# A change to a kernel

A Trainium2 kernel in raw Bass. Each change is traced through the code before it is run; then its result is given, and at the end why.

## The inputs

From the reference program:

~~~python
kernel_name = 'mk_vit_tower_d1_tok_img768_r4_67b490'
~~~

The reference program's inputs, by name, type and shape:

~~~text
x: float32 [64, 3, 128, 128]
L0_tok_conv_w: float32 [192, 3, 16, 16]
L0_tok_conv_b: float32 [192]
L0_tok_wq: float32 [192, 192]
L0_tok_bq: float32 [192]
L0_tok_wk: float32 [192, 192]
L0_tok_bk: float32 [192]
L0_tok_wv: float32 [192, 192]
L0_tok_bv: float32 [192]
L0_tok_wo: float32 [192, 192]
L0_tok_bo: float32 [192]
L0_attn_ln_gamma: float32 [192]
L0_attn_ln_beta: float32 [192]
L0_attn_uv_W: float32 [192, 896]
L0_attn_uv_b: float32 [896]
L0_attn_gamma_qk: float32 [2, 128]
L0_attn_beta_qk: float32 [2, 128]
L0_attn_w_rel: float32 [255]
L0_attn_o_W: float32 [384, 192]
L0_attn_o_b: float32 [192]
L0_ffn_Wr: float32 [8, 192]
L0_ffn_W1: float32 [8, 768, 192]
L0_ffn_b1: float32 [8, 768]
L0_ffn_W2: float32 [8, 192, 768]
L0_ffn_b2: float32 [8, 192]
L0_ffn_sW1: float32 [768, 192]
L0_ffn_sb1: float32 [768]
L0_ffn_sW2: float32 [192, 768]
L0_ffn_sb2: float32 [192]
~~~

## The kernel

This version passes the check below. Parts that the changes do not touch are left out, as marked.

~~~python
import math
from contextlib import ExitStack
import concourse.bass as bass
from concourse import mybir
F32 = mybir.dt.float32
F32R = mybir.dt.float32r
I32 = mybir.dt.int32
U32 = mybir.dt.uint32
ALU = mybir.AluOpType
ACT = mybir.ActivationFunctionType
AX = mybir.AxisListType
P = 128
B, CH, IMG, PATCH = 64, 3, 128, 16
EMB, HEADS = 192, 12
L = (IMG // PATCH) ** 2
T = B * L
HD = EMB // HEADS
PAIRS = HEADS // 2
GT = 512
G = T // GT
SUB = GT // P
NT = T // P
KP = CH * PATCH * PATCH // P
# ... lines 24 to 26 left out
REST = 97
E_GAU, S_GAU = 384, 128
EC = E_GAU // P
NE, TOPK = 8, 2
HID = 4 * EMB
HK = HID // P
SLOT = 2 * P
SLOTS = (T * TOPK) // SLOT + NE - 1
ROW = EMB + 2
# ... lines 36 to 39 left out
HT, HS = GT // 2, SUB // 2
REGION = T
PIECE = REGION // G
BATCHES = ((0, NT - 2 * SUB), (NT - 2 * SUB, NT))
BT = NT - 2 * SUB
HALVES = 2 * G
HP = HK // 2
MIXED = 6
def declare(nc):
    shapes = dict(
        patches=[G, P, KP, GT], w_conv=[P, KP, EMB], b_conv=[P, 2], w_qkv=[P, 3, 3 * EMB],
        head_mask=[P, 2], w_o=[HC + 1, 2, EMB], w_uv=[P, 3, WUV], ln_gamma=[P, 3], ln_beta=[P, 2, REST],
        qk_gain=[P, 2, 2], qk_shift=[P, 2, 2], rope=[P, 2, L], rel_bias=[P, P], w_gau=[P, EC, EMB],
        b_gau=[1, EMB], w_route=[P, 2, NE], w1=[NE, P, 3, HID], w2=[P, NE, HK, EMB], b2=[1, NE * EMB],
        ws1=[P, 3, HID], ws2=[P, HK, EMB], bs2=[1, EMB], consts=[P, 2 * P + 2 * NE + SLOTS + 2],
    )
    d = {k: nc.dram_tensor(k, s, F32, kind="ExternalInput").ap() for k, s in shapes.items()}
    d["pad_rows"] = nc.dram_tensor("pad_rows", [PIECE, ROW], F32, kind="ExternalInput").ap()
    d["token_ids"] = nc.dram_tensor("token_ids", [P, NT], F32, kind="ExternalInput").ap()
    d["out"] = nc.dram_tensor("out", [T + SLOT, EMB], F32, kind="ExternalOutput").ap()
    d["x3t"] = nc.dram_tensor("x3t", [G, P, 2, GT], F32, kind="Internal").ap()
    d["h2"] = nc.dram_tensor("h2_of_groups", [G, P, SUB, EMB], F32, kind="Internal").ap()
    d["slot_rows"] = nc.dram_tensor("slot_rows", [NE * REGION + SLOT, ROW], F32, kind="Internal").ap()
# ... lines 63 to 68 left out
class Floor:
    def __init__(self, nc, at):
        self.nc, self.at = nc, at
    def __call__(self, name, shape, dt=F32):
        t = self.nc.alloc_sbuf_tensor_at(name, shape, dt, offset=self.at)
        self.at += -(-4 * math.prod(shape[1:]) // 32) * 32
        return t
def flat(t):
    return t[:].rearrange("p a b -> p (a b)") if len(t.shape) == 3 else t[:].rearrange("p a b c -> p (a b c)")
class Packed:
    def __init__(self, sb, name, cols):
# ... lines 80 to 82 left out
        self.rest = sb(name + "_rest", [REST, cols], F32R)
# ... lines 84 to 91 left out
def round_weights(act, w, raw, done):
    act.activation(w.hi[:], raw[0], ACT.Copy).then_inc(done, 1)
    act.activation(w.both[:], raw[1], ACT.Copy).then_inc(done, 1)
    act.activation(w.rest[:], raw[2][0:REST], ACT.Copy).then_inc(done, 1)
def rest_of_weights(dve, w, raw, rounded, done):
    dve.wait_ge(rounded, 1)
    dve.tensor_tensor(w.lo[:], raw[0], w.hi[:].bitcast(F32), ALU.subtract).then_inc(done, 1)
    dve.wait_ge(rounded, 3)
    dve.tensor_tensor(w.rest[0:TAIL], raw[2][0:TAIL], w.rest[0:TAIL].bitcast(F32), ALU.subtract).then_inc(done, 1)
    dve.tensor_tensor(w.rest[REST - 1:REST], raw[2][REST - 1:REST], w.rest[REST - 1:REST].bitcast(F32), ALU.subtract).then_inc(done, 1)
def build_program(nc, d):
    with ExitStack() as whole:
        psum = whole.enter_context(nc.psum_tensor("psum", [P, 8, 512], F32))
        tower(nc, d, whole, psum)
def tower(nc, d, scope, psum):
    def sem(name):
        return scope.enter_context(nc.semaphore(name))
    kept = Floor(nc, -(-nc.sbuf_base // 32) * 32)
    w2_flat = kept("w2_sb", [P, NT * ROW + KP * GT])
    w2 = w2_flat[:, 0:NE * HK * EMB].rearrange("p (e c n) -> p e c n", c=HK, n=EMB)
# ... lines 112 to 118 stand in the diff
    experts_iota = consts[:, 2 * P:2 * P + NE]
    region_starts = consts[:, 2 * P + NE:2 * P + 2 * NE]
    slot_starts = consts[:, 2 * P + 2 * NE:2 * P + 2 * NE + SLOTS + 1]
    not_bias_hi = consts[:, 2 * P + 2 * NE + SLOTS + 1:2 * P + 2 * NE + SLOTS + 2]
    b_conv = kept("b_conv_sb", [P, 2])
    head_mask = kept("head_mask_sb", [P, 2])
    gamma = kept("gamma_sb", [P, 3])
    qk_gain = kept("qk_gain_sb", [P, 2, 2])
    qk_shift = kept("qk_shift_sb", [P, 2, 2])
# ... lines 128 to 136 left out
    ones_at = kept.at
    rope = kept("rope_sb", [P, 2, L])
    conv_at = kept.at
# ... lines 140 to 143 left out
    qkv_at = kept.at
    w_qkv = Packed(kept, "w_qkv", 3 * EMB)
    tok = Packed(kept, "tok", GT)
    qk_at = kept.at
# ... lines 148 to 151 left out
    softmax_at = kept.at
# ... lines 153 to 157 left out
    att_end = kept.at
# ... lines 159 to 162 left out
    uv_end = kept.at
# ... lines 164 to 170 left out
    beta = h1_plus[:].rearrange("p s e -> p (s e)")[:, 0:2 * REST].rearrange("p (j r) -> p j r", r=REST)
# ... lines 172 to 180 left out
    h2 = kept("h2", [P, SUB, EMB])
    x3 = kept("x3", [P, SUB, EMB])
    x3_t = gated[:, 0:2]
    end_at = kept.at
    ones = Floor(nc, ones_at)("ones", [P, P])
    after_conv = Floor(nc, conv_at)
    ws1 = Packed(after_conv, "ws1", HID)
    xs_t = Packed(after_conv, "xs_t", HT)
    y_slot_at = after_conv.at
    x3_in = after_conv("x3_in", [P, 2, HT])
    out_rows = after_conv("out_rows", [P, 2, HS, EMB])
    y_slot = Floor(nc, y_slot_at)("y_slot", [P, 2, 2, EMB])
    assert after_conv.at <= qkv_at
    after_qkv = Floor(nc, qkv_at)
    h_t_at = after_qkv.at
    hs_hi = after_qkv("hs_hi", [P, HK, HT], F32R)
    hs_lo = after_qkv("hs_lo", [P, HK, HT], F32R)
    h_t = Floor(nc, h_t_at)("h_t", [P, 2, HK, SLOT])
    bs2 = after_qkv("bs2_sb", [P, EMB])
    rows_f = after_qkv("rows_f", [P, TOPK, NT])
    rows = after_qkv("rows", [P, TOPK, NT], U32)
    gate = after_qkv("gate", [P, 3, NT])
# ... lines 203 to 205 left out
    slot_expert = after_qkv("slot_expert", [1, SLOTS + 1], I32)
    slot_row_f = after_qkv("slot_row_f", [1, SLOTS + 1])
    slot_row = after_qkv("slot_row", [1, SLOTS + 1], I32)
    padded_i = after_qkv("padded_i", [1, NE], I32)
    padded = after_qkv("padded", [1, NE])
    ends = after_qkv("ends", [1, 2, NE])
    jump = after_qkv("jump", [1, NE])
    tokens = after_qkv("tokens", [P, 2], U32)
    assert after_qkv.at <= qk_at
# ... lines 215 to 221 stand in the diff
    mask = after_scores("mask", [P, BT, NE])
    place = after_scores("place", [P, BT, NE])
    x_slot = Floor(nc, x_slot_at)("x_slot", [P, 2, 2, ROW])
    top = after_scores("top", [P, TOPK, BT])
    at_expert = after_scores("at_expert", [P, BT])
    gap = after_scores("gap", [P, BT])
# ... lines 228 to 234 stand in the diff
    RANKS = 4
    PARTS = ((0, BT // 2), (BT // 2, BT), (BT, NT))
    def of_expert(e, i, n=P):
        return w1[0:n, 4 * HID * e + HID * i:4 * HID * e + HID * (i + 1)]
    def hs_bank(n):
        return (2, 3)[n % 2] if n < HP * MIXED else (2, 3, 6, 7)[n % 4]
    def ys_bank(m):
        return (0, 1)[m % 2] if m < HS * MIXED else (0, 1, 5)[m % 3]
    def before(bank, n):
        return max((m + 1 for m in range(n) if bank(m) == bank(n)), default=0)
# ... lines 245 to 251 left out
    pads_in, ws1_in, ws2_in, bs2_in = sem("pads_in"), sem("ws1_in"), sem("ws2_in"), sem("bs2_in")
# ... lines 253 to 267 left out
    probs_t_act, probs_t_dve = sem("probs_t_act"), sem("probs_t_dve")
    inv_ready, att_ready, att_t_ready, h1_ready = sem("inv_ready"), sem("att_ready"), sem("att_t_ready"), sem("h1_ready")
    stat_step, var1_ready, coef_step, coef1_ready = sem("stat_step"), sem("var1_ready"), sem("coef_step"), sem("coef1_ready")
    xn_ready, h1_plus_act, h1_plus_ready = sem("xn_ready"), sem("h1_plus_act"), sem("h1_plus_ready")
    tanh_ready, silu_ready = sem("tanh_ready"), sem("silu_ready")
    rope_1_ready, rope_2_half, rope_2_ready, rope_ready = sem("rope_1_ready"), sem("rope_2_half"), sem("rope_2_ready"), sem("rope_ready")
    biased_ready, kern_ready, gated_ready = sem("biased_ready"), sem("kern_ready"), sem("gated_ready")
    h2_ready, var2_ready, coef2_ready, x3_ready, x3_t_ready = sem("h2_ready"), sem("var2_ready"), sem("coef2_ready"), sem("x3_ready"), sem("x3_t_ready")
    logits_read, coef2_step = sem("logits_read"), sem("coef2_step")
    dve_passed, pe_passed = sem("dve_passed"), sem("pe_passed")
    h2_kept, x3_kept, x3_t_kept = sem("h2_kept"), sem("x3_kept"), sem("x3_t_kept")
    x3t_in, b2_in, w2_in, h2_loaded = sem("x3t_in"), sem("b2_in"), sem("w2_in"), sem("h2_loaded")
    shared_hi, shared_lo, one_rows_copied, bias_scaled = sem("shared_hi"), sem("shared_lo"), sem("one_rows_copied"), sem("bias_scaled")
    x_hi, x_lo, hs_done, hs_hi_ready, hs_lo_ready = sem("x_hi"), sem("x_lo"), sem("hs_done"), sem("hs_hi_ready"), sem("hs_lo_ready")
    ys_done, h2_plus, shared_ready, out_stored = sem("ys_done"), sem("h2_plus"), sem("shared_ready"), sem("out_stored")
    ones_ready, mask_ready, ranks_done, route_step = sem("ones_ready"), sem("mask_ready"), sem("ranks_done"), sem("route_step")
    ranks_read = sem("ranks_read")
    gates_ready = sem("gates_ready")
    gap_ready, gap_exp, table_ready = sem("gap_ready"), sem("gap_exp"), sem("table_ready")
    rows_ready, gate_set, base_set = sem("rows_ready"), sem("gate_set"), sem("base_set")
    sent = [[sem(f"sent{q}_{k}") for k in range(TOPK)] for q in range(len(PARTS))]
    meta_ready = sem("meta_ready")
    x_slot_in = [sem("x_slot_in0"), sem("x_slot_in1")]
    x_turned, x_t_hi, x_t_lo = sem("x_turned"), sem("x_t_hi"), sem("x_t_lo")
    w1_main_in, w1_tail_in, w1_hi, w1_lo = sem("w1_main_in"), sem("w1_tail_in"), sem("w1_hi"), sem("w1_lo")
    w1_by_act, w1_by_dve = sem("w1_by_act"), sem("w1_by_dve")
# ... lines 294 to 300 stand in the diff
    w_conv_raw = probs[:].rearrange("p s a h k -> p (s a h k)")[:, 0:KP * EMB].rearrange("p (c n) -> p c n", n=EMB)
    patch_weights = [(w_conv_raw, d["w_conv"]), (b_conv, d["b_conv"])]
    qkv_weights = [(t, d["w_qkv"][:, i]) for i, t in enumerate(qkv_raw)]
    weights = [(t, d["w_uv"][:, i]) for i, t in enumerate(uv_raw)]
    weights += [
        (head_mask, d["head_mask"]),
        (w_o, d["w_o"]), (gamma, d["ln_gamma"]), (beta, d["ln_beta"]),
        (qk_gain, d["qk_gain"]), (qk_shift, d["qk_shift"]), (rope, d["rope"]), (rel_bias, d["rel_bias"]),
        (w_gau, d["w_gau"]), (w_route, d["w_route"]), (consts, d["consts"]),
# ... lines 310 to 328 left out
    def v_dest(half, i):
        t = v_ones[64 * i:64 * i + 64, 2 * half:2 * half + 2, :, i, :]
        return t.rearrange("p s a (h e) -> p (s a) h e", e=VH)[:, :, :, 0:HD]
    def v_src(half, i):
        t = psum[64 * i:64 * i + 64, half, 0:2 * EMB]
# ... lines 334 to 347 left out
    def _(sp):
# ... lines 349 to 360 left out
        def store_h2(g):
            sp.wait_ge(h2_ready, 2 * g + 2)
            sp.dma_start(d["h2"][bass.ds(g, 1)].rearrange("a p s e -> p (a s) e"), h2[:]).then_inc(h2_kept, 16)
# ... lines 364 to 369 left out
        def fill_pads(g):
            regions = d["slot_rows"][0:NE * REGION, :].rearrange("(e p) w -> e p w", p=REGION)
            piece = regions[:, bass.ds(PIECE * g, PIECE), :].rearrange("e (a p) w -> a e (p w)", a=16)
            pads = d["pad_rows"].rearrange("(a p) w -> a (p w)", a=16).unsqueeze(1).broadcast_to([16, NE, PIECE // 16 * ROW])
# ... lines 374 to 388 left out
        fill_pads(G - 1)
        def load_x3(h):
            g, half = h // 2, h % 2
            sp.wait_ge(x3_t_kept, 32 * g + 32)
            t = slice(HT * half, HT * half + HT)
            for j, n in ((0, P), (1, TAIL)):
                sp.dma_start(x3_in[0:n, j, :], d["x3t"][g, 0:n, j, t]).then_inc(x3t_in, 16)
        def load_h2(h):
            g, half = h // 2, h % 2
            sp.wait_ge(h2_kept, 16 * g + 16)
            least(sp, out_stored, 16 * (h - 1))
            sp.dma_start(out_rows[:, half], d["h2"][g, :, HS * half:HS * half + HS, :]).then_inc(h2_loaded, 16)
# ... lines 401 to 417 stand in the diff
        sp.wait_ge(patches_split, KP * G)
        for i, t in enumerate(ws1_raw):
            sp.dma_start(t, d["ws1"][:, i]).then_inc(ws1_in, 16)
        store_h2(G - 3)
        sp.wait_ge(chunk_done, KP * G)
        load_x3(0)
        load_h2(0)
# ... lines 425 to 438 stand in the diff
                sp.wait_ge(x_lo, 2 * h + 2)
                load_x3(h + 1)
# ... lines 441 to 449 stand in the diff
                sp.wait_ge(part[k], 16 * (b - a))
        sp.wait_ge(table_ready, 1)
        load(0, 0)
        load(1, 1)
        with sp.Fori(0, (SLOTS - 1) // 2) as i:
            sp.wait_ge(x_turned, 2 * i + 1)
            sp.wait_ge(meta_ready, 2 * i + 1)
            load(2 * i + 2, 0)
# ... lines 458 to 460 left out
        sp.wait_ge(out_stored, 16 * HALVES)
    @block.gpsimd
    def _(pool):
# ... lines 464 to 472 left out
        for n, (of, value) in enumerate(((slice(TAIL, REST), 0.0), (slice(TAIL, TAIL + 1), 1.0), (slice(REST - 1, REST), 1.0))):
# ... lines 474 to 523 left out
        def load_w2(experts):
            for e in experts:
                pool.dma_start(w2[:, e], d["w2"][:, e]).then_inc(w2_in, 16)
# ... lines 527 to 540 left out
        for n, (tile, value) in enumerate(((ones[:], 1.0), (x3_in[TAIL:REST, 1, :], 0.0), (x3_in[TAIL:TAIL + 1, 1, :], 1.0),
                                           (x3_in[REST - 1:REST, 1, :], 1.0))):
# ... lines 543 to 554 left out
        send(1, 0, 2)
        all_sent(0, 0)
        put_gates(0, 1)
        send(0, 1, 3)
        all_sent(1, 0)
        put_gates(1, 1)
        send(1, 1, 4)
        pool.wait_ge(x3_kept, 16 * G)
        pool.wait_ge(rows_ready, 2)
# ... lines 564 to 572 stand in the diff
        put_gates(2, 1)
        send(2, 1, 6)
# ... lines 575 to 581 stand in the diff
            apart(pool, pool_passed)
            pool.tensor_copy(meta[:, bass.ds(s, 1)].rearrange("p a j w -> p (a j) w"), x_slot[:, par, :, EMB:ROW]).then_inc(meta_ready, 1)
        def add_rows(s, par, half):
            take_meta(s + 1, 1 - par, half + par)
            pool.wait_ge(meta_ready, s + 1)
            least(pool, added, 32 * s)
            for j in range(2):
                apart(pool, pool_passed)
                pool.tensor_copy(tokens[:, j:j + 1], meta[:, bass.ds(s, 1), j, 1]).then_inc(tokens_ready, 1)
# ... lines 591 to 600 left out
    def _(act):
        def round_patches(g, chunks=(0, KP)):
            least(act, patches_in, 16 * g)
            for c in range(*chunks):
# ... lines 605 to 607 left out
                act.activation(patch_hi[:, c % RING, :], patches[:, c, :], ACT.Copy).then_inc(patches_rounded, 1)
# ... lines 609 to 617 left out
        def q_a_out(g):
            least(act, scores_done, SUB * g)
            act.wait_ge(qk_done, 3 * g + 1)
            for h in range(2):
                act.activation(q_a[:, :, h, :], images(psum[:, 2, :]), ACT.Copy, scale=head_mask[:, h:h + 1]).then_inc(qk_by_act, 1)
        def k_out(g):
            act.wait_ge(qk_done, 3 * g + 2)
            for a in range(2):
                act.activation(k_b[32 * a:32 * a + 32, a, :], psum[64 + 32 * a:96 + 32 * a, 3, :], ACT.Copy).then_inc(qk_by_act, 1)
            act.wait_ge(qk_done, 3 * g + 3)
            for a in range(2):
                act.activation(k_a[32 * a:32 * a + 32, a, :], psum[32 * a:32 * a + 32, 4, :], ACT.Copy).then_inc(qk_by_act, 1)
        def v_out(g, half):
            least(act, pv_done, SUB * g)
            act.wait_ge(v_done, 2 * g + half + 1)
            for i in range(2):
                act.activation(v_dest(half, i), v_src(half, i), ACT.Copy).then_inc(v_ready, 1)
# ... lines 635 to 638 left out
        def probs_t_out(g, s):
            act.wait_ge(probs_turned, SUB * g + s + 1)
            least(act, pv_done, SUB * g + s - 1)
            act.activation(probs_t[:, s % 2, 0:3, :], psum[:, score_banks(s), 0:384], ACT.Copy).then_inc(probs_t_act, 1)
        def att_t_out(g, s):
            act.wait_ge(att_turned, SUB * g + s + 1)
            least(act, proj_done, SUB * g + s - 1)
            act.activation(att_t[0:HC, s % 2, :, :].rearrange("p h (i q) -> p i h q", i=2),
                           psum[0:HC, 5, 0:2 * P].rearrange("p (i h q) -> p i h q", i=2, h=2), ACT.Copy)\
               .then_inc(att_t_ready, 1)
        def h1_out(g, s):
# ... lines 650 to 652 left out
            act.activation(h1[:, s, :], psum[:, 5, 2 * P:2 * P + EMB], ACT.Copy).then_inc(h1_ready, 1)
# ... lines 654 to 659 left out
        def xn_t_out(g, j):
            act.wait_ge(xn_turned, 2 * g + j + 1)
            least(act, uv_done, 9 * g)
            for part in ([xn_t.hi[:]] if j == 0 else [xn_t.both[0:TAIL], xn_t.rest[0:TAIL]]):
                act.activation(part, psum[0:part.shape[0], 6 + j, :], ACT.Copy).then_inc(xn_hi, 1)
# ... lines 665 to 670 left out
        def x3_t_out(g, j):
# ... lines 672 to 675 left out
            act.activation(x3_t[0:n, j, :], psum[0:n, 5, :], ACT.Copy).then_inc(x3_t_ready, 1)
        def x3_out(g):
# ... lines 678 to 680 left out
            for s in range(SUB):
                act.activation(x3[:, s, :], h2[:, s, :], ACT.Identity, scale=coef2[:, 1, s:s + 1],
# ... lines 683 to 760 left out
        def store_h2(g):
            act.wait_ge(h2_ready, 2 * g + 2)
            act.dma_start(d["h2"][g], h2[:]).then_inc(h2_kept, 16)
# ... lines 764 to 766 left out
        def store_x3_t(g):
            act.wait_ge(x3_t_ready, 2 * g + 2)
            for j, n in ((0, P), (1, TAIL)):
                act.dma_start(d["x3t"][g, 0:n, j, :], x3_t[0:n, j, :]).then_inc(x3_t_kept, 16)
        def shared_weights(i):
            act.wait_ge(ws1_in, 48)
            act.wait_ge(chunk_done, KP * G)
            tile, raw = ((ws1.hi[:], ws1_raw[0]), (ws1.both[:], ws1_raw[1]), (ws1.rest[:], ws1_raw[2][0:REST]))[i]
            act.activation(tile, raw, ACT.Copy).then_inc(shared_hi, 1)
# ... lines 776 to 782 stand in the diff
        def x_hi_out(h):
            act.wait_ge(x3t_in, 32 * (h + 1))
            least(act, hs_done, HP * h)
            act.activation(xs_t.hi[:], x3_in[:, 0, :], ACT.Copy).then_inc(x_hi, 1)
            for part in (xs_t.both[0:TAIL], xs_t.rest[0:TAIL]):
                act.activation(part, x3_in[0:TAIL, 1, :], ACT.Copy).then_inc(x_hi, 1)
        def hs_hi_out(h, pairs=range(HP)):
            least(act, ys_done, HS * h)
            act.wait_ge(v_done, 2 * G)
            for b in pairs:
# ... lines 793 to 799 stand in the diff
            if e == 3:
                act.wait_ge(route_done, 2 * G)
# ... lines 802 to 812 stand in the diff
            act.activation(gate[:, 2, a:b], gap[:, 0:b - a], ACT.Exp).then_inc(gap_exp, 1)
        def last(g):
            b = g - 1
            residual(b)
            exp(g, 2)
            att_t_out(g, 0)
            tanh_of(b, 5)
            h1_out(g, 0)
            shared_weights(0)
            att_t_out(g, 1)
            exp(g, 3)
            tanh_of(b, 6)
            h1_out(g, 1)
            shared_weights(1)
            probs_t_out(g, 2)
            tanh_of(b, 7)
            shared_weights(2)
            probs_t_out(g, 3)
# ... lines 831 to 836 stand in the diff
            hs_hi_out(0, (1,))
            att_t_out(g, 3)
# ... lines 839 to 845 stand in the diff
            hs_hi_out(1)
            x_hi_out(2)
            tanh_of(g, 0)
            store_h2(b)
            x3_out(b)
            store_x3(b)
            tanh_of(g, 1)
            x3_t_out(b, 0)
# ... lines 854 to 860 left out
            hs_hi_out(2, (2,))
            x_hi_out(3)
            residual(g)
            tanh_of(g, 5)
            tanh_of(g, 6)
            hs_hi_out(3, (0,))
            tanh_of(g, 7)
            hs_hi_out(3, (1,))
# ... lines 869 to 874 stand in the diff
            x3_out(g)
            store_x3(g)
            hs_hi_out(5, (0,))
            x3_t_out(g, 0)
            hs_hi_out(5, (1,))
            x3_t_out(g, 1)
# ... lines 881 to 896 stand in the diff
        act.wait_ge(const_ready, N_CONST)
        act.wait_ge(qkv_in, 48)
        round_weights(act, w_qkv, qkv_raw, qkv_hi)
        act.wait_ge(rows_set, 3)
        for t in (tok, xn_t):
            act.activation(t.rest[TAIL:REST], biased[TAIL:REST].rearrange("p s n -> p (s n)"), ACT.Copy).then_inc(rows_copied, 1)
        conv_out(0, 0)
        conv_out(0, 1)
# ... lines 905 to 915 left out
        def x_t_out(s):
            act.wait_ge(x_turned, s + 1)
            least(act, h_done, HK // 2 * s)
            act.activation(xs_t.hi[:], psum[:, RANKS, 0:SLOT], ACT.Copy).then_inc(x_t_hi, 1)
            for part in (xs_t.both[0:TAIL], xs_t.rest[0:TAIL]):
                act.activation(part, psum[0:TAIL, RANKS, SLOT:2 * SLOT], ACT.Copy).then_inc(x_t_hi, 1)
        def h_out(s, par, b):
            least(act, y_done, 2 * s - 2)
            act.wait_ge(h_done, HK // 2 * s + b + 1)
            act.activation(h_t[:, par, 2 * b:2 * b + 2, :].rearrange("p c t -> p (c t)"), h_pair(b), ACT.Relu).then_inc(h_by_act, 1)
        def y_out(s):
            act.wait_ge(meta_ready, s + 1)
            least(act, added, 32 * s)
            for j in range(2):
                act.wait_ge(y_plain_ready, 2 * s + j + 1)
                act.activation(y_slot[:, j, 1, :], y_slot[:, j, 0, :], ACT.Copy, scale=meta[:, bass.ds(s, 1), j, 0]).then_inc(y_ready, 1)
        def w1_out(s):
            e = act.value_load(slot_expert[0:1, bass.ds(s, 1)], min_val=0, max_val=NE - 1)
            least(act, h_done, HK // 2 * s)
            for now, i in ((ws1.hi, 0), (ws1.both, 2)):
                act.activation(now[:], w1[:, bass.ds(4 * HID * e + HID * i, HID)], ACT.Copy).then_inc(w1_by_act, 1)
        def step(s, par, half):
# ... lines 938 to 942 left out
        act.wait_ge(hs_done, HP * HALVES)
# ... lines 944 to 946 left out
        act.wait_ge(w1_lo, 2 * NE)
# ... lines 948 to 951 left out
        act.wait_ge(out_stored, 16 * HALVES)
# ... lines 953 to 955 left out
    def _(pe):
# ... lines 957 to 984 left out
        def v(g, half):
            for s in range(2):
                t = P * (2 * half + s)
                m = product(pe, psum[:, half, EMB * s:EMB * s + EMB], tok.activations(slice(t, t + P)),
# ... lines 989 to 1073 left out
        def gau(g, half, xn_count):
# ... lines 1075 to 1077 left out
            for s in (2 * half, 2 * half + 1):
                for c in range(EC):
                    m = mm(psum[:, 7 - half, EMB * (s % 2):EMB * (s % 2) + EMB], gated[:, c, P * s:P * s + P],
# ... lines 1081 to 1192 left out
        def hs(h, pairs=range(HP)):
            if h == 0 and 0 in pairs:
                pe.wait_ge(shared_hi, 3)
                pe.wait_ge(shared_lo, 2)
# ... lines 1197 to 1199 left out
            if h == MIXED:
# ... lines 1201 to 1210 left out
        def ys(h, subtiles=range(HS)):
            if h == 0 and 0 in subtiles:
                pe.wait_ge(shared_hi, 4)
                pe.wait_ge(shared_lo, 3)
                pe.wait_ge(probs_t_act, SUB * G)
                pe.wait_ge(probs_t_dve, SUB * G)
            for s in subtiles:
                m = HS * h + s
# ... lines 1219 to 1221 left out
                for c in range(HK):
                    if c % 2 == 0:
                        pe.wait_ge(hs_lo_ready, HP * h + c // 2 + 1)
                    for i, (h_part, w_part) in enumerate(((hs_hi, ws2_hi), (hs_hi, ws2_lo), (hs_lo, ws2_hi))):
                        mul = pe.matmul(psum[:, ys_bank(m), 0:EMB], h_part[:, c, P * s:P * s + P], w_part[:, c, :],
                                        start=(c == 0 and i == 0), stop=(c == HK - 1 and i == 2))
# ... lines 1228 to 1237 left out
        def last(g):
# ... lines 1239 to 1313 left out
            for h in range(MIXED, HALVES):
                hs(h)
                if h == MIXED:
# ... lines 1317 to 1331 left out
        for n in range(2):
            for j in range(2):
                k = TAIL if j else P
                m = mm(psum[0:REST, 6 + n, :], beta[0:k, j, :], uv_raw[j][0:k, 512 * n:512 * n + 512], j == 0, j == 1)
# ... lines 1336 to 1345 left out
        def turn_x(s, par, half):
            pe.wait_ge(x_slot_in[par], 16 * (half + 1))
# ... lines 1348 to 1352 left out
        def h(s):
# ... lines 1354 to 1357 left out
            for b in range(HK // 2):
# ... lines 1359 to 1363 left out
        def y(s, par, e):
            pe.wait_ge(h_by_act, 2 * s + 2)
            pe.wait_ge(h_by_dve, s + 1)
            for j in range(2):
                least(pe, y_plain_ready, 2 * s + j - 1)
                for c in range(HK):
                    m = pe.matmul(psum[:, j, 0:EMB], h_t[:, par, c, P * j:P * j + P],
                                  w2[:, bass.ds(e, 1), c, :].rearrange("p a n -> p (a n)"), start=(c == 0), stop=(c == HK - 1))
                m.then_inc(y_done, 1)
        def step(s, par, half):
            before = expert(s - 1)
            h(s)
            turn_x(s + 1, 1 - par, half + par)
# ... lines 1377 to 1381 left out
        pe.wait_ge(w2_in, 16 * NE)
        pe.wait_ge(table_ready, 1)
        pe.wait_ge(shared_ready, HS * HALVES)
# ... lines 1385 to 1387 left out
    def _(dve):
# ... lines 1389 to 1399 left out
        def fold_norm():
# ... lines 1401 to 1403 left out
            raw = uv_raw[2][0:REST].rearrange("p (a b) -> p a b", a=2)
            fold(dve.scalar_tensor_tensor(raw, raw, gamma[0:REST, 2:3], psum[0:REST, 6:8, :], ALU.mult, ALU.add), N_FOLDS)
        def split_patches(g, chunks=(0, KP)):
            for c in range(*chunks):
                dve.wait_ge(patches_rounded, KP * g + c + 1)
                dve.tensor_tensor(patch_lo[:, c % RING, :], patches[:, c, :], patch_hi[:, c % RING, :].bitcast(F32), ALU.subtract).then_inc(patches_split, 1)
        def tok_lo_out(g, j):
# ... lines 1411 to 1414 left out
            dve.scalar_tensor_tensor(lo, psum[0:n, j, :], b_conv[0:n, j:j + 1], hi.bitcast(F32), ALU.add, ALU.subtract).then_inc(tok_lo, 1)
        def xn_lo_out(g, j):
# ... lines 1417 to 1419 left out
            dve.tensor_tensor(lo, psum[0:hi.shape[0], 6 + j, :], hi.bitcast(F32), ALU.subtract).then_inc(xn_lo, 1)
# ... lines 1421 to 1428 left out
        def shift(g, s):
# ... lines 1430 to 1435 left out
            dve.tensor_tensor(probs[:, s % 2].rearrange("p a i k -> p i a k"), x, top.unsqueeze(3).broadcast_to([P, 2, PAIRS, L]), ALU.subtract)\
# ... lines 1437 to 1466 left out
        def xn_out(g):
            dve.wait_ge(coef1_ready, 2 * g + 2)
            least(dve, xn_turned, 2 * g)
            for s in range(SUB):
                dve.tensor_scalar(xn[:, s, :], h1[:, s, :], mean_var1[:, s, 0:1], coef[:, 7, s:s + 1],
                                  ALU.subtract, ALU.mult).then_inc(xn_ready, 1)
# ... lines 1473 to 1505 left out
        def h2_out(g, half):
            dve.wait_ge(gau_done, 2 * g + half + 1)
            dve.wait_ge(h1_plus_ready, g + 1)
            least(dve, h2_kept, 16 * g)
            s = slice(2 * half, 2 * half + 2)
            dve.tensor_tensor(h2[:, s, :], psum[:, 7 - half, 0:2 * EMB].rearrange("p (s e) -> p s e", e=EMB),
                              h1_plus[:, s, :], ALU.add).then_inc(h2_ready, 1)
        def moments2(g, stat_base):
            dve.wait_ge(h2_ready, 2 * g + 2)
            least(dve, coef2_ready, g)
            for s in range(SUB):
                dve.bn_stats(stats2[:, s, :], h2[:, s, :]).then_inc(stat_step, 1)
# ... lines 1518 to 1612 left out
        def pick(batch, k):
            a, b = BATCHES[batch]
            n = b - a
            logits, at = logits_all[:, a:b], at_expert[:, 0:n]
# ... lines 1617 to 1622 left out
            link(dve.tensor_reduce(at, place[:, 0:n], AX.X, ALU.min))
            link(dve.tensor_tensor(chosen[:, k, 0:n], by_token(experts_iota, n), by_expert(at, n), ALU.is_equal))
            if k == 0:
                link(dve.scalar_tensor_tensor(logits, chosen[:, 0, 0:n], -FAR, logits, ALU.mult, ALU.add))
            else:
                dve.tensor_tensor(gap[:, 0:n], top[:, 1, 0:n], top[:, 0, 0:n], ALU.subtract).then_inc(gap_ready, 1)
                dve.tensor_tensor(mask[:, 0:n], chosen[:, 0, 0:n], chosen[:, 1, 0:n], ALU.add).then_inc(mask_ready, 1)
        def read_ranks(batch):
# ... lines 1631 to 1636 left out
            link(dve.tensor_tensor(place[:, 0:n], ranks, running[:, 0, 0:n], ALU.subtract))
# ... lines 1638 to 1641 left out
        def prefix(batch):
            n = BATCHES[batch][1] - BATCHES[batch][0]
            at, hop = 0, 1
            while hop < n:
                link(dve.tensor_tensor(running[:, 1 - at, hop:n], running[:, at, hop:n], running[:, at, 0:n - hop], ALU.add))
                link(dve.tensor_copy(running[:, 1 - at, 0:hop], running[:, at, 0:hop]))
                at, hop = 1 - at, 2 * hop
            return at
        def place_rows(batch, at):
            a, b = BATCHES[batch]
            n = b - a
            link(dve.tensor_tensor(place[:, 0:n], place[:, 0:n], running[:, at, 0:n], ALU.add))
            link(dve.tensor_tensor(place[:, 0:n], place[:, 0:n], by_token(counts[:, batch, :], n), ALU.add))
            link(dve.tensor_tensor(counts[:, batch + 1, :], counts[:, batch, :], running[:, at, n - 1, :], ALU.add))
            for k in range(TOPK):
                link(dve.tensor_tensor(running[:, 1 - at, 0:n], chosen[:, k, 0:n], place[:, 0:n], ALU.mult))
                link(dve.tensor_reduce(rows_f[:, k, a:b], running[:, 1 - at, 0:n], AX.X, ALU.add))
# ... lines 1659 to 1665 left out
            dve.tensor_tensor(gate[:, 1, a:b], gate[:, 2, a:b], gate[:, 0, a:b], ALU.mult).then_inc(gates_ready, 1)
        def rest_lo(rest, raw):
            return dve.scalar_tensor_tensor(rest, rest.bitcast(F32), not_bias_hi[0:REST], raw, ALU.mult, ALU.add)
        def shared_weights(i):
            if i == 0:
                dve.wait_ge(shared_hi, 1)
                dve.tensor_tensor(ws1.lo[:], ws1_raw[0], ws1.hi[:].bitcast(F32), ALU.subtract).then_inc(shared_lo, 1)
            elif i == 1:
                dve.wait_ge(shared_hi, 3)
# ... lines 1675 to 1681 stand in the diff
        def x_lo_out(h):
            dve.wait_ge(x_hi, 3 * h + 3)
            least(dve, hs_done, HP * h)
            dve.tensor_tensor(xs_t.lo[:], x3_in[:, 0, :], xs_t.hi[:].bitcast(F32), ALU.subtract).then_inc(x_lo, 1)
            dve.tensor_tensor(xs_t.both[TAIL:P], x3_in[0:TAIL, 1, :], xs_t.both[0:TAIL].bitcast(F32), ALU.subtract).then_inc(x_lo, 1)
        def hs_lo_out(h, pairs=range(HP)):
            least(dve, ys_done, HS * h)
            for b in pairs:
                n, cols = HP * h + b, slice(SLOT * 2 * b, SLOT * 2 * (b + 1))
                dve.wait_ge(hs_hi_ready, n + 1)
                dve.scalar_tensor_tensor(flat(hs_lo)[:, cols], psum[:, hs_bank(n), :], 0.0, flat(hs_hi)[:, cols].bitcast(F32), ALU.max, ALU.subtract)\
                   .then_inc(hs_lo_ready, 1)
        def ys_out(h, subtiles=range(HS)):
            if 0 in subtiles:
                dve.wait_ge(h2_loaded, 16 * (h + 1))
                dve.wait_ge(bias_scaled, 1)
                dve.tensor_tensor(out_rows[:, h % 2], out_rows[:, h % 2], bs2[:].unsqueeze(1).broadcast_to([P, HS, EMB]), ALU.add).then_inc(h2_plus, 1)
                dve.wait_ge(h2_plus, h + 1)
            for s in subtiles:
                m = HS * h + s
                dve.wait_ge(ys_done, m + 1)
                row = out_rows[:, h % 2, s, :]
                dve.scalar_tensor_tensor(row, psum[:, ys_bank(m), 0:EMB], 0.1 * TOPK, row, ALU.mult, ALU.add)\
# ... lines 1705 to 1713 stand in the diff
            link(dve.tensor_scalar(padded_i[:], padded[:], float(SLOT - 1), None, ALU.add))
            link(dve.tensor_single_scalar(padded_i[:], padded_i[:], -SLOT, ALU.bitwise_and))
            link(dve.tensor_copy(padded[:], padded_i[:]))
            link(dve.tensor_copy(ends[:, 0], padded[:]))
            last = 0
            for hop in (1, 2, 4):
                link(dve.tensor_tensor(ends[:, 1 - last, hop:], ends[:, last, hop:], ends[:, last, :NE - hop], ALU.add))
                link(dve.tensor_copy(ends[:, 1 - last, :hop], ends[:, last, :hop]))
                last = 1 - last
# ... lines 1723 to 1731 left out
        def last(g):
# ... lines 1733 to 1736 left out
            shift(g, 3)
            kern_out(b)
            silu(b, 6)
            shared_weights(0)
            probs_t_out(g, 2)
            silu(b, 7)
            normalise(g, 2)
            shared_weights(1)
            probs_t_out(g, 3)
# ... lines 1746 to 1751 stand in the diff
            hs_lo_out(0, (1,))
            gate_out(b, 1)
            pick(0, 1)
            gate_out(b, 2)
            for s in range(SUB):
                moments1(g, s)
# ... lines 1758 to 1764 stand in the diff
            h2_out(b, 0)
            xn_lo_out(g, 0)
            xn_lo_out(g, 1)
            ys_out(0)
            h2_out(b, 1)
            moments2(b, 16 * g)
            hs_lo_out(1)
            x_lo_out(2)
            silu(g, 0)
            at = prefix(0)
            silu(g, 1)
            place_rows(0, at)
# ... lines 1777 to 1797 left out
            hs_lo_out(3, (2,))
            x_lo_out(4)
            gate_out(g, 0)
            ys_out(3, (0,))
            gate_out(g, 1)
            ys_out(3, (1,))
            gate_out(g, 2)
            hs_lo_out(4)
            x_lo_out(5)
# ... lines 1807 to 1817 stand in the diff
            x_lo_out(7)
            read_ranks(1)
            at = prefix(1)
# ... lines 1821 to 1835 stand in the diff
        dve.wait_ge(const_ready, N_CONST)
        rest_of_weights(dve, w_qkv, qkv_raw, qkv_hi, qkv_lo)
        tok_lo_out(0, 0)
        tok_lo_out(0, 1)
        dve.wait_ge(weights_in, ALL_WEIGHTS)
        rotary_tables()
        qk_out(0)
        shift(0, 0)
        shift(0, 1)
# ... lines 1845 to 1850 left out
        def x_lo_of_slot(s):
            dve.wait_ge(x_t_hi, 3 * s + 3)
            least(dve, h_done, HK // 2 * s)
            dve.tensor_tensor(xs_t.lo[:], psum[:, RANKS, 0:SLOT], xs_t.hi[:].bitcast(F32), ALU.subtract).then_inc(x_t_lo, 1)
            dve.tensor_tensor(xs_t.both[TAIL:P], psum[0:TAIL, RANKS, SLOT:2 * SLOT], xs_t.both[0:TAIL].bitcast(F32), ALU.subtract).then_inc(x_t_lo, 1)
        def h_out(s, par):
            least(dve, y_done, 2 * s - 2)
            dve.wait_ge(h_done, HK // 2 * s + 2)
# ... lines 1859 to 1866 left out
        def w1_out(s):
            e = dve.value_load(slot_expert[0:1, bass.ds(s, 1)], min_val=0, max_val=NE - 1)
            least(dve, h_done, HK // 2 * s)
            for now, i, n in ((ws1.lo, 1, P), (ws1.rest, 3, REST)):
                dve.tensor_copy(now[:], w1[0:n, bass.ds(4 * HID * e + HID * i, HID)]).then_inc(w1_by_dve, 1)
        def step(s, par, half):
# ... lines 1873 to 1877 left out
        dve.wait_ge(b2_in, 16)
        dve.wait_ge(hs_done, HP * HALVES)
        x_lo_of_slot(0)
        w1_out(0)
        dve.wait_ge(w1_hi, 3 * NE)
# ... lines 1883 to 1885 left out
        dve.wait_ge(out_stored, 16 * HALVES)
        slots(dve, step)
        y_out(SLOTS - 1)
def lay_out(x):
# ... lines 1890 to 1898 left out
    def packed(w, bias):
# ... lines 1900 to 1902 left out
        t[TAIL, 2] = t[REST - 1, 2] = bias
# ... lines 1904 to 1921 left out
    ln_beta = np.zeros((P, 2, REST), np.float32)
    ln_beta[:, 0, [TAIL, REST - 1]] = a["L0_attn_ln_beta"][:P, None]
    ln_beta[:TAIL, 1, [TAIL, REST - 1]] = a["L0_attn_ln_beta"][P:, None]
# ... lines 1925 to 1929 left out
    half = S_GAU // 2
    inv_freq = np.power(np.float32(10000.0), -np.arange(half, dtype=np.float32) / half).astype(np.float32)
# ... lines 1932 to 1945 left out
    pad_rows = np.zeros((PIECE, ROW), np.float32)
    pad_rows[:, EMB + 1] = T + np.arange(PIECE) % SLOT
    token_ids = (np.arange(NT)[None, :] * P + np.arange(P)[:, None]).astype(np.float32)
    w1 = np.stack([packed(a["L0_ffn_W1"][e].T, a["L0_ffn_b1"][e]) for e in range(NE)])
    w2 = a["L0_ffn_W2"].transpose(0, 2, 1).reshape(NE, HK, P, EMB).transpose(2, 0, 1, 3)
    w = dict(
# ... lines 1952 to 1955 left out
        w_route=w_route, w1=w1, w2=w2, b2=a["L0_ffn_b2"].reshape(1, -1),
        ws1=packed(a["L0_ffn_sW1"].T, a["L0_ffn_sb1"]), ws2=a["L0_ffn_sW2"].T.reshape(HK, P, EMB).transpose(1, 0, 2),
# ... lines 1958 to 1967 left out
~~~

## The check

Each version is built for the chip and then run in the instruction-level simulator with its race detector on. The run must end, and the outputs must be finite and agree with the reference within bounds. A version can fail by a data race, a semaphore race, a deadlock, NaN or inf, wrong values, a read of memory that it has not written, or a refusal by the build. The simulator fills memory that was never written with NaN and refuses most reads of bytes that still belong to an earlier tile.

## Change 1, to the kernel above

~~~diff
--- before.py
+++ after.py
@@ -112,7 +112,6 @@
     x3_all = w2_flat[:, 0:NT * ROW].rearrange("p (t w) -> p t w", w=ROW)
     patches = w2_flat[:, NT * ROW:NT * ROW + KP * GT].rearrange("p (c t) -> p c t", t=GT)
     ws1_raw = [w2_flat[:, NT * ROW + HID * i:NT * ROW + HID * i + HID] for i in range(3)]
-    ws2_raw = w2_flat[:, NT * ROW:NT * ROW + HK * EMB].rearrange("p (c n) -> p c n", n=EMB)
     logits_all = kept("logits_all", [P, NT, NE])
     consts = kept("consts_sb", [P, 2 * P + 2 * NE + SLOTS + 2])
     ident, tri = consts[:, 0:P], consts[:, P:2 * P]
@@ -215,7 +214,9 @@
     after_scores = Floor(nc, qk_at)
     ws2_hi = after_scores("ws2_hi", [P, HK, EMB], F32R)
     ws2_lo = after_scores("ws2_lo", [P, HK, EMB], F32R)
+    b2_at = after_scores.at
     b2 = after_scores("b2_sb", [P, NE, EMB])
+    ws2_raw = Floor(nc, b2_at)("ws2_raw", [P, HK, EMB])
     x_slot_at = after_scores.at
     chosen = after_scores("chosen", [P, TOPK, BT, NE])
     running = after_scores("running", [P, 2, BT, NE])
@@ -228,7 +229,7 @@
     counts = after_scores("counts", [P, 3, NE])
     assert after_scores.at <= softmax_at
     after_softmax = Floor(nc, softmax_at)
-    w1_raw = [after_softmax(f"w1_raw{i}", [P, HID]) for i in range(3)]
+    w1_raw = [[after_softmax(f"w1_raw{i}", [P, HID])[:] for i in range(3)], ws1_raw]
     w1_at = after_softmax.at
     w1 = after_softmax("w1", [P, NE * 4 * HID], F32R)
     assert w1_at + 16 * HID <= att_end and w1_at + 3 * 16 * HID <= uv_end and after_softmax.at <= end_at
@@ -294,7 +295,9 @@
     h_done, h_by_act, h_by_dve = sem("h_done"), sem("h_by_act"), sem("h_by_dve")
     y_done, y_plain_ready, y_ready = sem("y_done"), sem("y_plain_ready"), sem("y_ready")
     tokens_ready, added, pool_passed = sem("tokens_ready"), sem("added"), sem("pool_passed")
-    FIRST_W1 = MIXED + 1
+    RAW_OF = (0, 1, 0, 1, 0, 1, 0, 0)
+    EARLIER_RAW = tuple(max((i for i in range(e) if RAW_OF[i] == RAW_OF[e]), default=-1) for e in range(NE))
+    W1_HALF = 4
     qkv_raw = [v_nat[:].rearrange("p s e -> p (s e)")[:, 3 * EMB * i:3 * EMB * i + 3 * EMB] for i in range(2)]
     qkv_raw.append(u_t[:].rearrange("p c t -> p (c t)")[:, 0:3 * EMB])
     uv_raw = [t[:].rearrange("p q t -> p (q t)") for t in (base, rope_1, rope_2)]
@@ -401,17 +404,14 @@
         def store(h):
             sp.wait_ge(shared_ready, HS * h + HS)
             sp.dma_start(d["out"][HT * h:HT * h + HT, :].rearrange("(s p) e -> p s e", p=P), out_rows[:, h % 2]).then_inc(out_stored, 16)
-        def load_w1_main(e):
-            if e > 0:
-                sp.wait_ge(w1_hi, 3 * e - 2)
-                sp.wait_ge(w1_lo, 2 * e - 1)
-            sp.dma_start(w1_raw[0][:], d["w1"][e, :, 0, :]).then_inc(w1_main_in, 16)
-        def load_w1_tail(e):
-            if e > 0:
-                sp.wait_ge(w1_hi, 3 * e)
-                sp.wait_ge(w1_lo, 2 * e)
+        def load_w1(e):
+            if EARLIER_RAW[e] >= 0:
+                sp.wait_ge(w1_hi, 3 * EARLIER_RAW[e] + 3)
+                sp.wait_ge(w1_lo, 2 * EARLIER_RAW[e] + 2)
+            raw = w1_raw[RAW_OF[e]]
+            sp.dma_start(raw[0], d["w1"][e, :, 0, :]).then_inc(w1_main_in, 16)
             for i, n in ((1, P), (2, REST)):
-                sp.dma_start(w1_raw[i][0:n], d["w1"][e, 0:n, i, :]).then_inc(w1_tail_in, 16)
+                sp.dma_start(raw[i][0:n], d["w1"][e, 0:n, i, :]).then_inc(w1_tail_in, 16)
         def load(s, par):
             row = sp.value_load(slot_row[0:1, bass.ds(s, 1)], min_val=0, max_val=NE * REGION)
             sp.dma_start(x_slot[:, par], d["slot_rows"][bass.ds(row, SLOT), :].rearrange("(j p) w -> p j w", p=P)).then_inc(x_slot_in[par], 16)
@@ -425,14 +425,13 @@
         sp.wait_ge(v_done, 2 * G)
         sp.dma_start(bs2[:], d["bs2"].broadcast_to([P, EMB])).then_inc(bs2_in, 16)
         store_x3(G - 3)
-        sp.wait_ge(shared_hi, 3)
-        sp.wait_ge(shared_lo, 2)
-        sp.dma_start(ws2_raw, d["ws2"]).then_inc(ws2_in, 16)
         sp.wait_ge(scores_done, SUB * G)
+        sp.dma_start(ws2_raw[:], d["ws2"]).then_inc(ws2_in, 16)
+        sp.wait_ge(shared_lo, 3)
         sp.dma_start(b2[:].rearrange("p e n -> p (e n)"), d["b2"].broadcast_to([P, NE * EMB])).then_inc(b2_in, 16)
         sp.wait_ge(proj_done, SUB * G)
-        load_w1_main(0)
-        load_w1_tail(0)
+        load_w1(0)
+        load_w1(1)
         for h in range(HALVES):
             if h + 1 < HALVES:
                 sp.wait_ge(x_hi, 3 * h + 3)
@@ -441,9 +440,8 @@
             if h > 0:
                 load_h2(h)
                 store(h - 1)
-            if FIRST_W1 <= h < FIRST_W1 + NE - 1:
-                load_w1_main(h - FIRST_W1 + 1)
-                load_w1_tail(h - FIRST_W1 + 1)
+            if W1_HALF < h < W1_HALF + NE - 1:
+                load_w1(h - W1_HALF + 1)
         store(HALVES - 1)
         for (a, b), part in zip(PARTS, sent):
             for k in range(TOPK):
@@ -564,9 +562,6 @@
         pool.wait_ge(gates_ready, 2)
         put_gates(2, 0)
         send(2, 0, 5)
-        pool.wait_ge(shared_hi, 4)
-        pool.wait_ge(shared_lo, 3)
-        load_w2(range(6, NE))
         all_sent(0, 1)
         load_w2(range(0, 2))
         all_sent(2, 0)
@@ -575,7 +570,9 @@
         all_sent(1, 1)
         load_w2(range(2, 4))
         all_sent(2, 1)
-        load_w2(range(4, 6))
+        pool.wait_ge(w1_hi, 3 * 6)
+        pool.wait_ge(w1_lo, 2 * 6)
+        load_w2(range(4, NE))
         pool.wait_ge(out_stored, 16 * HALVES)
         def take_meta(s, par, half):
             pool.wait_ge(x_slot_in[par], 16 * (half + 1))
@@ -776,7 +773,7 @@
         def shared_weights_2():
             act.wait_ge(ws2_in, 16)
             act.wait_ge(scores_done, SUB * G)
-            act.activation(ws2_hi[:], ws2_raw, ACT.Copy).then_inc(shared_hi, 1)
+            act.activation(ws2_hi[:], ws2_raw[:], ACT.Copy).then_inc(shared_hi, 1)
         def one_rows():
             act.wait_ge(ones_ready, 4)
             act.activation(xs_t.rest[TAIL:REST], x3_in[TAIL:REST, 1, :], ACT.Copy).then_inc(one_rows_copied, 1)
@@ -793,7 +790,7 @@
                 n = HP * h + b
                 act.wait_ge(hs_done, n + 1)
                 act.activation(flat(hs_hi)[:, SLOT * 2 * b:SLOT * 2 * (b + 1)], psum[:, hs_bank(n), :], ACT.Relu).then_inc(hs_hi_ready, 1)
-        def w1_main_hi(e):
+        def w1_hi_out(e):
             act.wait_ge(w1_main_in, 16 * (e + 1))
             if e == 1:
                 act.wait_ge(uv_done, 9 * G)
@@ -802,11 +799,10 @@
                 act.wait_ge(x3_t_kept, 32 * G)
                 act.wait_ge(x3_kept, 16 * G)
                 act.wait_ge(h2_kept, 16 * G)
-            act.activation(of_expert(e, 0), w1_raw[0][:], ACT.Copy).then_inc(w1_hi, 1)
-        def w1_tail_hi(e):
+            act.activation(of_expert(e, 0), w1_raw[RAW_OF[e]][0], ACT.Copy).then_inc(w1_hi, 1)
             act.wait_ge(w1_tail_in, 32 * (e + 1))
-            act.activation(of_expert(e, 3, REST), w1_raw[2][0:REST], ACT.Copy).then_inc(w1_hi, 1)
-            act.activation(of_expert(e, 2), w1_raw[1][:], ACT.Copy).then_inc(w1_hi, 1)
+            act.activation(of_expert(e, 3, REST), w1_raw[RAW_OF[e]][2][0:REST], ACT.Copy).then_inc(w1_hi, 1)
+            act.activation(of_expert(e, 2), w1_raw[RAW_OF[e]][1], ACT.Copy).then_inc(w1_hi, 1)
         def gate_exp(batch):
             a, b = BATCHES[batch]
             act.wait_ge(gap_ready, batch + 1)
@@ -831,6 +827,7 @@
             one_rows()
             x_hi_out(0)
             tanh_of(b, 8)
+            shared_weights_2()
             att_t_out(g, 2)
             hs_hi_out(0, (0,))
             h1_out(g, 2)
@@ -839,7 +836,6 @@
             h1_out(g, 3)
             hs_hi_out(0, (2,))
             x_hi_out(1)
-            shared_weights_2()
             gate_exp(0)
             xn_t_out(g, 0)
             xn_t_out(g, 1)
@@ -869,6 +865,7 @@
             tanh_of(g, 8)
             hs_hi_out(3, (2,))
             x_hi_out(4)
+            w1_hi_out(0)
             hs_hi_out(4)
             x_hi_out(5)
             store_h2(g)
@@ -881,16 +878,15 @@
             store_x3_t(g)
             hs_hi_out(5, (2,))
             x_hi_out(6)
+            w1_hi_out(1)
             for h in range(MIXED, HALVES):
-                e = h - MIXED
                 hs_hi_out(h)
                 if h + 1 < HALVES:
                     x_hi_out(h + 1)
                 if h == MIXED:
                     gate_exp(1)
-                if e < NE:
-                    w1_main_hi(e)
-                    w1_tail_hi(e)
+                if h - W1_HALF < NE:
+                    w1_hi_out(h - W1_HALF)
         act.wait_ge(patch_weights_in, 32)
         act.activation(w_conv_hi[:], w_conv_raw, ACT.Copy).then_inc(w_conv_rounded, 1)
         round_patches(0)
@@ -1675,7 +1671,7 @@
                 rest_lo(ws1.rest[:], ws1_raw[2][0:REST]).then_inc(shared_lo, 1)
             else:
                 dve.wait_ge(shared_hi, 4)
-                dve.tensor_tensor(ws2_lo[:], ws2_raw, ws2_hi[:].bitcast(F32), ALU.subtract).then_inc(shared_lo, 1)
+                dve.tensor_tensor(ws2_lo[:], ws2_raw[:], ws2_hi[:].bitcast(F32), ALU.subtract).then_inc(shared_lo, 1)
         def shared_bias():
             dve.wait_ge(bs2_in, 16)
             dve.tensor_scalar(bs2[:], bs2[:], 0.1 * TOPK, None, ALU.mult).then_inc(bias_scaled, 1)
@@ -1705,9 +1701,9 @@
                    .then_inc(shared_ready, 1)
         def w1_lo_out(e):
             dve.wait_ge(w1_hi, 3 * e + 1)
-            dve.tensor_tensor(of_expert(e, 1), w1_raw[0][:], of_expert(e, 0).bitcast(F32), ALU.subtract).then_inc(w1_lo, 1)
+            dve.tensor_tensor(of_expert(e, 1), w1_raw[RAW_OF[e]][0], of_expert(e, 0).bitcast(F32), ALU.subtract).then_inc(w1_lo, 1)
             dve.wait_ge(w1_hi, 3 * e + 2)
-            rest_lo(of_expert(e, 3, REST), w1_raw[2][0:REST]).then_inc(w1_lo, 1)
+            rest_lo(of_expert(e, 3, REST), w1_raw[RAW_OF[e]][2][0:REST]).then_inc(w1_lo, 1)
         def slot_experts():
             head = slice(0, 1)
             link(dve.tensor_tensor(padded[:], counts[head, 2, :], region_starts[head], ALU.subtract))
@@ -1746,6 +1742,7 @@
             x_lo_out(0)
             silu(b, 8)
             pick(0, 0)
+            shared_weights(2)
             hs_lo_out(0, (0,))
             gate_out(b, 0)
             normalise(g, 3)
@@ -1758,7 +1755,6 @@
             moments1_end(g, 16 * g - 8)
             hs_lo_out(0, (2,))
             x_lo_out(1)
-            shared_weights(2)
             xn_out(g)
             shared_bias()
             read_ranks(0)
@@ -1807,11 +1803,13 @@
             h2_out(g, 0)
             h2_out(g, 1)
             moments2(g, 16 * g + 8)
+            w1_lo_out(0)
             ys_out(4)
             hs_lo_out(5)
             x_lo_out(6)
             logits_out(g)
             ys_out(5)
+            w1_lo_out(1)
             pick(1, 0)
             pick(1, 1)
             hs_lo_out(6)
@@ -1821,15 +1819,16 @@
             place_rows(1, at)
             gates(1)
             ys_out(6)
+            w1_lo_out(2)
             for h in range(MIXED + 1, HALVES):
                 hs_lo_out(h)
                 if h + 1 < HALVES:
                     x_lo_out(h + 1)
-                if h - MIXED - 1 < NE:
-                    w1_lo_out(h - MIXED - 1)
-                if h == HALVES - 2:
+                if h == W1_HALF + NE:
                     slot_experts()
                 ys_out(h)
+                if h - W1_HALF < NE:
+                    w1_lo_out(h - W1_HALF)
         dve.wait_ge(w_conv_rounded, 1)
         dve.tensor_tensor(w_conv_lo[:], w_conv_raw, w_conv_hi[:].bitcast(F32), ALU.subtract).then_inc(w_conv_split, 1)
         split_patches(0)
~~~

### Trace

1. Hunks in order.
 - `ws2_raw` leaves `w2_flat` and becomes a tile at `b2_at`, under `b2`.
 - `w1_raw` becomes two sets, its own tiles and `ws1_raw`.
 - `RAW_OF`, `EARLIER_RAW` and `W1_HALF = 4` replace `FIRST_W1`.
 - SP: one `load_w1`. The ws2 DMA waits on `scores_done`, the b2 DMA on `shared_lo` 3. `load_w1(0)` and `load_w1(1)` are issued together, the others at h = 5..10.
 - Pool: the early load of w2 experts 6 and 7 goes. Experts 4..7 load after `w1_hi` 18 and `w1_lo` 12.
 - ACT: `w1_hi_out` merges two functions. `shared_weights_2` and experts 0, 1, 2.. move earlier.
 - DVE: `shared_weights(2)`, `w1_lo_out` and `slot_experts` move.

2. Geometry of `w2_flat`. NT·ROW = 6208 floats, KP·GT = 3072, total 9280. `ws1_raw` covers 6208..8512. w2 expert e covers 1152e..1152e+1152, so expert 4 ends at 5760, expert 5 is 5760..6912, expert 6 ends at 8064 and expert 7 at 9216. Experts 5, 6 and 7 overlap raw set 1.

3. Does a w2 load overwrite raw set 1 too soon? `RAW_OF` = (0,1,0,1,0,1,0,0), so its last user is expert 5. Its final reads raise `w1_hi` to 18 and `w1_lo` to 12, exactly the two pool waits before `load_w2(range(4, NE))`. The x3 rows under experts 4 and 5 are covered by `all_sent(2, 1)`, which stays ahead. Experts 0..3 end at 4608, below `ws1_raw`, and keep their `all_sent` calls.

4. The removed pool wait on `shared_hi` 4 and `shared_lo` 3 guarded ws1_raw/ws2_raw against w2 experts 6 and 7. Is set 1 free of shared weights when `load_w1(1)` writes it? SP waits `shared_lo` 3. The third DVE increment follows `dve.wait_ge(shared_hi, 4)`, so all three ACT reads and both DVE reads of `ws1_raw` have completed. The older `patches` bytes were released by `sp.wait_ge(patches_split, KP * G)` before the ws1 load.

5. New `ws2_raw`: HK·EMB = 1152 floats, inside b2's 1536. The bytes formerly belong to the q/k area. The ws2 DMA follows `sp.wait_ge(scores_done, SUB * G)`, the same release that b2 used. The readers are ACT (`shared_hi` 4, after `ws2_in` 16) and DVE (`shared_lo` 3). The b2 DMA waits for `shared_lo` 3, which implies both. It stays out of `x_slot` and `chosen`, which begin after b2.

6. Can the earlier shared weights stall? ACT reaches `shared_weights_2` after `exp(g, 3)` and `x_hi_out(0)`. The last scores precede `exp(g, 3)`, so `scores_done` 32 is reachable. SP comes there after `v_done` 16, needed already for group 7's attention, and `store_x3(5)`, an earlier group. DVE then waits `shared_hi` 4 after `silu(b, 8)`. ACT needs nothing later from DVE: `normalise(g, 2)` is already past. No cycle.

7. EARLIER_RAW = (-1,-1,0,1,2,3,4,6). The trips on SP, beside h=7, where `load_w1(4)` wants expert 2 (9, 6), made at h=6:
 - h=5: `load_w1(2)` wants hi 3, lo 2. ACT gives hi after `x_hi_out(4)`, DVE gives lo before `ys_out(4)`, and `store(4)` has already waited for `ys_out(4)`.
 - h=6: `load_w1(3)` wants hi 6, lo 4. DVE gives it after `ys_out(5)`, ACT after `x_hi_out(6)`.
 - h=8: `load_w1(5)` wants expert 3, hi 12, lo 8, made at h=7.
 - h=9: `load_w1(6)` wants expert 4 (15, 10), made at h=8.
 - h=10: `load_w1(7)` wants expert 6 (21, 14), made at h=10.

8. Is h=10 a cycle? ACT makes expert 6 after `hs_hi_out(10)` and `x_hi_out(11)`. The latter needs `load_x3(11)`, issued earlier in SP's trip 10. DVE makes lo after `ys_out(10)`, which needs `load_h2(10)`, also issued earlier there. DVE's own order puts `ys_out(10)` before `x_lo_out(12)`, so x half 12 need not be loaded. Expert 7 is then consumed at h=11. It closes.

9. Destination bytes of w1. Expert 0 lies below `att_end` by the assert, and its raw load followed `proj_done` 32. Experts 1 and 2 lie below `uv_end`; ACT waits `uv_done` 72 at e=1 and keeps program order for e=2. Expert 3 now comes at h=7, still with `route_done` 16, `x3_t_kept`, `x3_kept` and `h2_kept`. `store_x3_t(g)` precedes it, and `logits_out(g)` precedes `ys_out(5)` on DVE. The exact tiles in these regions are left out, but the guards travel with the function.

10. Two loads share `w1_main_in`. `load_w1(0)` and `load_w1(1)` are both issued before anything waits, and ACT's first wait is `w1_main_in` 16. Can expert 1's completions meet it? The old code waited on `w1_hi` before issuing the second. The Trainium skill's DMA page says that two DMAs in flight sharing a semaphore can let such a wait pass early and that completion is not FIFO. The tail wait, 32 for expert 0, has the same shape.

11. Does the checker count it? `h2_loaded` has a similar form in the version known to pass, but with waits between its loads. `load_h2(0)` is issued ahead of the loop. `load_h2(1)` is issued at h=1 after `x_hi` 6 and `x_lo` 4; its `least(sp, out_stored, 0)` adds nothing. DVE runs `x_lo_out(1)` before `ys_out(0)`, the first wait on `h2_loaded` 16. So the second SP DMA on that semaphore may be open at an intermediate wait there, accepted by this check. The w1 pair is likewise issued on SP in order. This does not make the hardware order safe; it is evidence about the check only, and the doubt remains.

12. Within an expert, ACT reads raw[0], raw[2], raw[1]. DVE waits 3e+1 before the lo part and 3e+2 before rewriting the rest tile in place. Neither touches `of_expert(e, 2)`. Readers of raw finish at hi 3e+3 and lo 2e+2, as `load_w1` demands. ACT covers e = 0, 1, then h−4 = 2..7; DVE covers 0, 1, 2, then 3..7. Totals are 24 and 16, matching the final waits.

13. `slot_experts` moves from h=14 to h=12. Its input `counts[head, 2]` is written by `place_rows(1, at)` before the loop, and its consumers wait on `table_ready`. Operand types are unchanged: DMA to SBUF, ACT Copy to F32R, DVE subtract. `raw[i][0:n]` slices an access pattern, as `ws1_raw[2][0:REST]` already does.

14. Weighing: buffer reuse and progress close on printed waits. The riskiest new access is the w2 load of experts 5..7 over raw set 1, closed by `pool.wait_ge(w1_hi, 3 * 6)` and `pool.wait_ge(w1_lo, 2 * 6)`. The residual doubt is the shared `w1_main_in`, which would be a semaphore race if it were flagged. A pass is the likelier outcome.

Verdict before the run: it passes the check (chance of passing: 72 in 100).

### Result

The version failed with a semaphore race.

~~~text
SemaphoreRace: Activation (I-1866) waits for semaphore $226 w1_tail_in >= 32, which can be met by SP (I-294) (incremented it to 32) and also by SP (I-297) (incremented it to 64): on hardware the wait may pass after either.
~~~

## Trying a fix

Step 10 found it: the Activation's `act.wait_ge(w1_tail_in, 32 * (e + 1))` for expert 0 counts to 32 through SP I-294, while I-297 of the unwaited `load_w1(1)`, reaching 64, also meets it. Here each raw set gets its own semaphore, for the loads counted on `w1_main_in` too.

~~~diff
--- before.py
+++ after.py
@@ -291,5 +291,5 @@
     x_slot_in = [sem("x_slot_in0"), sem("x_slot_in1")]
     x_turned, x_t_hi, x_t_lo = sem("x_turned"), sem("x_t_hi"), sem("x_t_lo")
-    w1_main_in, w1_tail_in, w1_hi, w1_lo = sem("w1_main_in"), sem("w1_tail_in"), sem("w1_hi"), sem("w1_lo")
+    w1_in, w1_hi, w1_lo = [sem("w1_in0"), sem("w1_in1")], sem("w1_hi"), sem("w1_lo")
     w1_by_act, w1_by_dve = sem("w1_by_act"), sem("w1_by_dve")
     h_done, h_by_act, h_by_dve = sem("h_done"), sem("h_by_act"), sem("h_by_dve")
@@ -410,7 +410,7 @@
                 sp.wait_ge(w1_lo, 2 * EARLIER_RAW[e] + 2)
             raw = w1_raw[RAW_OF[e]]
-            sp.dma_start(raw[0], d["w1"][e, :, 0, :]).then_inc(w1_main_in, 16)
+            sp.dma_start(raw[0], d["w1"][e, :, 0, :]).then_inc(w1_in[RAW_OF[e]], 16)
             for i, n in ((1, P), (2, REST)):
-                sp.dma_start(raw[i][0:n], d["w1"][e, 0:n, i, :]).then_inc(w1_tail_in, 16)
+                sp.dma_start(raw[i][0:n], d["w1"][e, 0:n, i, :]).then_inc(w1_in[RAW_OF[e]], 16)
         def load(s, par):
             row = sp.value_load(slot_row[0:1, bass.ds(s, 1)], min_val=0, max_val=NE * REGION)
@@ -792,5 +792,5 @@
                 act.activation(flat(hs_hi)[:, SLOT * 2 * b:SLOT * 2 * (b + 1)], psum[:, hs_bank(n), :], ACT.Relu).then_inc(hs_hi_ready, 1)
         def w1_hi_out(e):
-            act.wait_ge(w1_main_in, 16 * (e + 1))
+            act.wait_ge(w1_in[RAW_OF[e]], 48 * RAW_OF[:e + 1].count(RAW_OF[e]))
             if e == 1:
                 act.wait_ge(uv_done, 9 * G)
@@ -801,5 +801,4 @@
                 act.wait_ge(h2_kept, 16 * G)
             act.activation(of_expert(e, 0), w1_raw[RAW_OF[e]][0], ACT.Copy).then_inc(w1_hi, 1)
-            act.wait_ge(w1_tail_in, 32 * (e + 1))
             act.activation(of_expert(e, 3, REST), w1_raw[RAW_OF[e]][2][0:REST], ACT.Copy).then_inc(w1_hi, 1)
             act.activation(of_expert(e, 2), w1_raw[RAW_OF[e]][1], ACT.Copy).then_inc(w1_hi, 1)
~~~

Each expert's three DMAs add 48 to its set's semaphore. A set's next load waits for `w1_hi` increments that follow the Activation's wait, so no later increment can meet it. Thresholds reach 240 on set 0 and 144 on set 1, and the semaphore total stays the same. Remaining risks are a left-out use of the old names and a data race in the earlier writes of experts 0 to 3. A pass is likelier. Chance of passing: 80 in 100.

The patched version passed the check.

The check confirms that the semaphore race is gone and that no second fault showed; no chip ran the patched version. The patch cures the fault. It gives up one overlap: the first `w1_hi` copy of an expert now waits for all three of its loads. `h2_loaded` still serves both halves' loads with one semaphore. The guess that nothing left out uses the old names held.

## Why change 1 failed

The message itself states the rule: a wait must not be one that an increment outside its count can also meet. Before the change, the tail load for expert 1 stood behind `sp.wait_ge(w1_hi, 3 * e)` and `sp.wait_ge(w1_lo, 2 * e)`, so ACT had already passed expert 0's wait.

On a chip this count alone would not tell the two loads apart. By the Trainium skill's DMA page, 97 partitions (a prime) use one engine, and the sequencer posts the other 15 at once. Two such loads give 30 immediately, so two more completions meet 32 (not run).

The trace in hindsight. Step 10 had the fault, including "The tail wait, 32 for expert 0, has the same shape". Step 11 then talked it away with `h2_loaded`, taking one accepted case as evidence for all. It did not compare operands: both `h2_loaded` loads cover 128 partitions, while the tail group holds `raw[2][0:REST]` with `REST = 97`, whose early 15 increments follow from the cited page. Likely that difference matters to the checker too, since the earlier `w1_main_in` wait, also between 128-partition loads, is not the one named. Its real treatment of equal shapes is not shown.

Step 14 named only `w1_main_in` as the residual doubt, though step 10 had named the tail wait too; the tail semaphore was the one reported. `h2_loaded` was in the earlier passing kernel, and the patched version leaves it as it was. The counts in steps 2, 7 and 8 hold on recount.

To carry over. When a change issues a second group of DMAs on a semaphore before the first group's wait has passed, test each wait against every increment outside its count that is ordered neither after the wait nor after the increments that it counted, and compute the engine count for each shape, since a 97-row load issued from SP posts 15 of its 16 at once. A similar pattern that once passed the check does not close the question.
